# A change to a kernel

A Trainium2 kernel in raw Bass. Each change is traced through the code before it is run; then its result is given, and at the end why.

## The inputs

From the reference program:

~~~python
kernel_name = 'mk_seq_postln_d1_jaxref_r8_093476'
_drawn_inputs = setup_inputs
def setup_inputs(seed: int=0):
    np.random.seed(seed)
    _w = jnp.asarray
    def _L0_attn_setup():
        import jax, jax.numpy as jnp
        import numpy as np
        HIDDEN = 256
        HEADS = 16
        HEAD_DIM = HIDDEN // HEADS
        NEG = -10000000000.0
        key = jax.random.key(seed)
        k1, k2, k3 = jax.random.split(key, 3)
        x = jax.random.normal(k1, (2, 256, HIDDEN), dtype=jnp.float32)
        w_qkv = jax.random.normal(k2, (HIDDEN, 3 * HIDDEN), dtype=jnp.float32) / np.sqrt(HIDDEN)
        w_out = jax.random.normal(k3, (HIDDEN, HIDDEN), dtype=jnp.float32) / np.sqrt(HIDDEN)
        return {'x': x, 'w_qkv': w_qkv, 'w_out': w_out}
    _L0_attn_in = _L0_attn_setup()
    def _L0_ffn_setup():
        import jax, jax.numpy as jnp
        import numpy as np
        NUM_EXPERTS = 32
        TOP_K = 4
        HIDDEN = 256
        INTER = 96
        key = jax.random.key(seed)
        k1, k2, k3, k4 = jax.random.split(key, 4)
        hidden_states = jax.random.normal(k1, (4, 64, HIDDEN), dtype=jnp.float32)
        gate = jax.random.normal(k2, (HIDDEN, NUM_EXPERTS), dtype=jnp.float32) * 0.02
        gate_up_proj = jax.random.normal(k3, (NUM_EXPERTS, HIDDEN, 2 * INTER), dtype=jnp.float32) * 0.02
        down_proj = jax.random.normal(k4, (NUM_EXPERTS, INTER, HIDDEN), dtype=jnp.float32) * 0.02
        return {'hidden_states': hidden_states, 'gate': gate, 'gate_up_proj': gate_up_proj, 'down_proj': down_proj}
    _L0_ffn_in = _L0_ffn_setup()
    _d = {'L0_attn_x': _L0_attn_in['x'], 'L0_attn_w_qkv': _L0_attn_in['w_qkv'], 'L0_attn_w_out': _L0_attn_in['w_out'], 'L0_ffn_gate': _L0_ffn_in['gate'], 'L0_ffn_gate_up_proj': _L0_ffn_in['gate_up_proj'], 'L0_ffn_down_proj': _L0_ffn_in['down_proj']}
    _x0 = _d['L0_attn_x']
    _d['L0_attn_x'] = jax.random.normal(jax.random.fold_in(jax.random.key(seed), 1), (4, 512, 256), dtype=_x0.dtype)
    del _x0
    return _d
def setup_inputs(seed=0):
    import zlib
    import numpy as np
    out = dict(_drawn_inputs(seed))
    spreads = {}
    factors = {'L0_ffn_gate': 8.0, 'L0_ffn_gate_up_proj': 8.0, 'L0_ffn_down_proj': 8.0}
    for name, (base, spread) in spreads.items():
        noise = np.random.default_rng([zlib.crc32(name.encode()), seed]).standard_normal(out[name].shape)
        drawn = base * np.exp(spread * noise) if base else spread * noise
        out[name] = jnp.asarray(drawn.astype(out[name].dtype))
    for name, factor in factors.items():
        out[name] = (out[name] * factor).astype(out[name].dtype)
    return out
~~~

## The kernel

This version passes the check below. Parts that the changes do not touch are left out, as marked.

~~~python
from contextlib import ExitStack
import concourse.bass as bass
from concourse import mybir
ALU = mybir.AluOpType
ACT = mybir.ActivationFunctionType
AX = mybir.AxisListType
F32 = mybir.dt.float32
BF16 = mybir.dt.bfloat16
I32 = mybir.dt.int32
B, S, D = 4, 512, 256
H, HD = 16, 16
NE, FF = 32, 96
NT = B * S // 128
EPS = 1e-5
RG = 3
LAG = 4
NPT = 4
TOPK = 4
HALF = 64
CAP = B * S + 128
ROW = D + 4
NXG = 22
WROW = 4 * FF + D
PE_MASKED = 28
WEIGHTS = ((0, 3, 75), (3, 3, 80), (6, 3, 120), (9, 3, 125), (12, 3, 130), (15, 4, 142), (19, 3, 145), (22, 3, 160),
           (25, 3, 163), (28, 4, 165))
NY = 22
PADDING = 1 << 20
LN_EXP_SET = 6
PAIRS = 8 * B
SPLITS = ((0, 3, 0), (48, 2, 1), (80, 1, 2))
QUADS = PAIRS // 2
PV_TILES = [(0,), (1,), (3, 2)]
EARLY = -(-((B - 1) * S * TOPK - 127 * NE) // 128) // 2 * 2
TILES = EARLY + (B * S * TOPK // HALF + NE - 2 * EARLY) // 2
TOGETHER = 8
ROUNDS = TILES // 2
FILLS = 4
ACT_FILLS = 12
CONSTS = ("ones", "idf1", "idf", "mneg0", "mneg", "idb", "low", "ui1", "ui2", "ui", "iot", "jcol", "ds", "onef",
          "pad0", "pad", "xp0", "v1")
READY = {name: n + 1 for n, name in enumerate(CONSTS)}
MISC = ("xt", "qk", "v", "xg", "wot", "wog", "sendmax", "norm", "att", "proj", "place", "count", "ends", "table",
        "ecount", "eends", "etable")
def make_plan():
    plan = [("inputs",), ("x", 1)]
    rows, placed = [], set()
    agenda = []
    def put(slot, *units):
        agenda.extend((slot, u) for u in units)
        agenda.sort(key=lambda entry: entry[0])
# ... lines 52 to 82 left out
    def run_slot(slot, most):
        due = [entry for entry in agenda if entry[0] <= slot]
        for entry in due:
            if entry[1][0] in MISC:
                if not most:
                    continue
                most -= 1
            agenda.remove(entry)
            follow(slot, entry[1])
# ... lines 92 to 110 left out
    put(15, ("x", 2))
    put(50, ("x", 3))
    put(5, ("small",))
    put(24, ("wot",))
    put(27, ("wog",))
    for b in range(B):
        put(max(5 * (8 * b - 2) + 4, 14), ("xg", b))
# ... lines 118 to 147 left out
    plan += rows
    plan += [("early",)]
    plan += [("rows", B - 1, q, k) for q in range(2) for k in range(TOPK)]
    plan += [("fill", n) for n in range(ACT_FILLS, NE, FILLS)]
    plan += [("count",), ("ends",), ("table",)]
    plan += [("rows", B - 1, q, k) for q in range(2, 4) for k in range(TOPK)]
    return plan
class Steps:
    def __init__(self):
        self.n = 0
    def one(self):
        self.n += 1
        return 1
def build(nc, x, w_qkv, w_out, gate, gup, dwn, out):
    ctx = ExitStack()
    with ctx:
        def sb(name, shape, dt):
            return ctx.enter_context(nc.sbuf_tensor(name, shape, dt))
        def sem(name):
            return ctx.enter_context(nc.semaphore(name))
        base = (nc.sbuf_base + 63) // 64 * 64
# ... lines 169 to 171 left out
        def at(name, shape, dt):
            n = 2 if dt == BF16 else 4
            for d in shape[1:]:
                n *= d
            t = nc.alloc_sbuf_tensor_at(name, shape, dt, offset=place[0])
            place[0] += (n + 63) // 64 * 64
            assert place[0] <= base + region, (name, place[0] - base)
            return t
        X = sb("X", [128, NT, D], F32)
        GT = sb("GT", [128, 2, NE], F32)
        MX = sb("MX", [128, 4, 4, 4], F32)
        NM = sb("NM", [16, 2, 2, 128], BF16)
        ST = sb("ST", [128, NT, 6], F32)
        MV = sb("MV", [128, NT, 2], F32)
        RS = sb("RS", [128, NT], F32)
        RZ = sb("RZ", [128, NT], F32)
        VE = sb("VE", [128, NT], F32)
        idf = sb("idf", [128, 128], F32)
        idb = sb("idb", [128, 128], BF16)
        mneg = sb("mneg", [128, 2, 128], BF16)
        XL = sb("XL", [128, B, 4, NE], F32)
        CS = sb("CS", [128, NE], F32)
        WOT = sb("WOT", [128, 2, D], F32)
        XP = sb("XP", [128, 4, TOPK, ROW], F32)
        LG = sb("LG", [128, 4, NE], F32)
        T8 = sb("T8", [128, 4, 8], F32)
        IX = sb("IX", [128, 4, 8], mybir.dt.uint32)
        IE = sb("IE", [128, 16], F32)
        OH = sb("OH", [128, 16, NE], F32)
        MB = sb("MB", [128, NT, NE], BF16)
        POS = sb("POS", [128, 4, NE], F32)
        BASE = sb("BASE", [128, 2, NE], F32)
        RF = sb("RF", [128, 16], F32)
        RI = sb("RI", [128, 2, 16], I32)
        EW = sb("EW", [128, 2, 4, TOPK], F32)
        SW = sb("SW", [128, 2, 4], F32)
        DS = sb("DS", [128, NT * TOPK], I32)
        iot = sb("iot", [128, NE], F32)
        jcol = sb("jcol", [128, 1], F32)
        ones = sb("ones", [128, 128], BF16)
        low = sb("low", [128, 128], BF16)
        ui = sb("ui", [NE, 3 * NE], BF16)
        onef = sb("onef", [128, 128], F32)
        pad = sb("pad", [128, ROW], F32)
        NC = sb("NC", [NE, 1], F32)
        NI = sb("NI", [NE, 2], I32)
        NB = sb("NB", [NE, 128], BF16)
        EB = sb("EB", [NE, 128], BF16)
        EU = sb("EU", [NE, 3], F32)
        UB = sb("UB", [NE, 128], BF16)
        EN = POS[:, :, :].rearrange("p q n -> p (q n)")
        TF = sb("TF", [128, 8], F32)
        TI = WOT[0:2, 0, 0:2 * (TILES - EARLY)].bitcast(I32)
        ETI = WOT[0:2, 1, 0:EARLY].bitcast(I32)
        FI = sb("FI", [1, NE], I32)
        DM = sb("DM", [1, 1], F32)
        W = at("W", [128, NE * WROW], F32)
        w_end = place[0]
        place[0] = base + 6 * WROW * 4
        XT = at("XT", [128, 2, 2, S], F32)
        WQ = at("WQ", [128, 2, 3 * D], F32)
        PA = at("PA", [128, 2, 3, 512], BF16)
        RE = at("RE", [128, 2, 512], F32)
        QS, KS, V = [None] * RG, [None] * RG, [None] * 2
# ... lines 236 to 243 left out
        PT = at("PT", [128, NPT, 5, 512], F32)
        at_at = place[0]
        AT = at("AT", [128, 2, 512], F32)
        AN = at("AN", [128, 4, D], F32)
        WO = at("WO", [128, 2, D + NE], F32)
        RAW = at("RAW", [128, 2, 512], F32)
        SM = at("SM", [128, 2, 16], F32)
        place[0] = w_end
        XG = at("XG", [128, NXG, ROW], F32)
        XGT = at("XGT", [128, 2, 2, 2, 128], F32)
        SG = at("SG", [128, 2, FF], F32)
        HH = at("HH", [128, 4, FF], F32)
        HT = at("HT", [FF, 2, 2, 128], F32)
        Y = at("Y", [128, NY, D], F32)
        WG = at("WG", [128, 4, 4 * FF], F32)
        WD = at("WD", [128, 4, D], F32)
        assert place[0] <= at_at, "the buffers of the experts end before those of the last chain"
        place[0] = base
        YL = at("YL", [128, NT // 2, 2, TOPK, D], F32)
        DG = at("DG", [128, NT, 128], F32)
        assert place[0] <= w_end, "the diagonals end with the weights"
        PS = ctx.enter_context(nc.psum_tensor("PS", [128, 8, 512], F32))
        SC = nc.dram_tensor("scratch_qk", [2, B, 2, 3, HD, 8, S], BF16)
        XS = nc.dram_tensor("scratch_slots", [NE * CAP + 128, ROW], F32)
        YK = nc.dram_tensor("scratch_y", [B * S * TOPK, D], F32)
# ... lines 269 to 272 left out
        plan = make_plan()
# ... lines 274 to 290 left out
        consts = sem("consts")
# ... lines 292 to 302 left out
        pv_full, raw_out, sum_recip = sem("pv_full"), sem("raw_out"), sem("sum_recip")
        ln_var, ln_rs, ln_bias, ln_out = sem("ln_var"), sem("ln_rs"), sem("ln_bias"), sem("ln_out")
        top_diff, top_exp, top_mask = sem("top_diff"), sem("top_exp"), sem("top_mask")
        row_of, fill_at = sem("row_of"), sem("fill_at")
        xp_row, xp_drain, xp_weight, xp_index = (sem(n) for n in ("xp_row", "xp_drain", "xp_weight", "xp_index"))
        xs_out = [sem(f"xs_out{q}") for q in range(4)]
        fill_out = sem("fill_out")
        tile_at, early_at = sem("tile_at"), sem("early_at")
        dve_step, act_step, pool_step = sem("dve_step"), sem("act_step"), sem("pool_step")
        xg_in = [sem(f"xg_in{r}") for r in range(NXG)]
        xgt_full, xgt_out = sem("xgt_full"), sem("xgt_out")
        gu_full, sg_out, hh_out = sem("gu_full"), sem("sg_out"), sem("hh_out")
        ht_full, ht_out = sem("ht_full"), sem("ht_out")
        y_full, y_out = sem("y_full"), sem("y_out")
# ... lines 317 to 321 left out
        def full(u):
            k, n = bank[u]
            return misc_full[k], n + 1
        def free(u):
            k, n = bank[u]
            return misc_free[k], n + 1
        def wait_misc(e, u):
            k, n = bank[u]
            if n:
                e.wait_ge(misc_free[k], n)
        def wait_const(e, *names):
            e.wait_ge(consts, max(READY[n] for n in names))
        def wait_st_group(e, g):
            if g >= 0:
                e.wait_ge(st_full, 20 * (g + 1))
        def wait_pv(e, p):
            if p >= 0:
                e.wait_ge(pv_full, p // 2 + 1)
        def wait_rows(e, b, q):
            if b:
                e.wait_ge(xs_out[q], 64 * b)
        def wait_all_rows(e):
            for q in range(4):
                e.wait_ge(xs_out[q], 64 * B)
        def pair_scores(u, h0, whole, both, two):
            if u < 2:
                return [(h0 + u, whole, 0)]
            if u < 4:
                return [(h0 + u - 2, both, 0), (h0 + u - 2, 3 - whole, 384)]
            return [(h0, two, 0), (h0 + 1, two, 256)]
        row_starts = {lo: range(lo, min(lo + TOGETHER, end)) for first, end in ((0, EARLY), (EARLY, TILES))
                      for lo in range(first, end, TOGETHER)}
        def table_piece(row, half, tiles):
            table, at = (ETI, 0) if tiles[0] < EARLY else (TI, half * (TILES - EARLY) - EARLY)
            return table[row:row + 1, at + tiles[0]:at + tiles[-1] + 1]
        def rows_landed(j):
            return sum(16 if t < EARLY else 32 for t in range(j % NXG, j + 1, NXG))
        def row_values(engine, row, most=NE * CAP):
            return nc.values_load_multi_w_load_instructions(
                row, engines=[engine], min_val=0, max_val=most,
                skip_runtime_bounds_check_because="counts of rows and experts bound what the tables hold")[1]
        block = ctx.enter_context(nc.Block())
        @block.sync
        def _(e):
            slot = {}
            def load_tile(j):
                if j >= NXG:
                    e.wait_ge(yk_out[(j - NXG) % NY], 16 * ((j - NXG) // NY + 1))
                halves = 1 if j < EARLY else 2
                rows = 128 // halves
                for n in range(halves):
                    if j in row_starts:
                        slot.update(zip([(t, n) for t in row_starts[j]],
                                        row_values(mybir.EngineType.SP, table_piece(0, n, row_starts[j]))))
                    e.dma_start(XG[rows * n:rows * n + rows, j % NXG, :],
                                XS[bass.ds(slot[j, n], rows), :]).then_inc(xg_in[j % NXG], 16)
            for u in plan:
# ... lines 379 to 448 left out
                    wait_pv(e, PAIRS - 1)
                    for j in range(EARLY):
                        load_tile(j)
                elif kind == "fill":
                    n, = a
                    e.wait_ge(fill_at, 1)
                    wait_const(e, "pad")
                    for v in row_values(mybir.EngineType.SP, FI[0:1, n:n + FILLS]):
                        e.dma_start(XS[bass.ds(v, HALF), :], pad[0:HALF, :]).then_inc(fill_out, 16)
            e.wait_ge(tile_at, 3)
            e.wait_ge(spare_in, 16)
            e.wait_ge(fill_out, 16 * NE)
            wait_all_rows(e)
            for j in range(EARLY, TILES):
                load_tile(j)
            for r in range(NY):
                e.wait_ge(yk_out[r], 16 * len(range(r, TILES, NY)))
            for t in range(0, NT, 2):
                for q in range(2):
# ... lines 468 to 473 left out
        def _(e):
            def keep_busy(n):
                for _ in range(n):
                    e.matmul(PS[:, 0, :], idb[:, :], idb[:, :].unsqueeze(1).broadcast_to([128, 4, 128]), start=True,
                             stop=True)
            idle = {("norm", B - 1, 3): 3, ("att", B - 1, 1): 4, ("proj", B - 1, 0): 3, ("place", B - 1): 20,
                    ("ends",): 11, ("table",): 7}
            for u in plan:
# ... lines 482 to 648 left out
                elif kind == "ends":
                    wait_misc(e, u)
                    wait_const(e, "ui")
                    e.wait_ge(tile_at, 1)
                    e.matmul(PS[:, k, 0:3 * NE], NB[:, :], ui[:, :], start=True, stop=True)
                    e.matmul(PS[:, k, 3 * NE:4 * NE], UB[:, :], ui[:, NE:2 * NE], start=True,
                             stop=True).then_inc(done, 1)
                elif kind == "ecount":
                    wait_misc(e, u)
# ... lines 658 to 669 left out
                elif kind == "etable":
                    wait_misc(e, u)
                    e.wait_ge(early_at, 2)
                    e.transpose(PS[0:2, k, 0:128], TF[:, 4:6], idf[:, :]).then_inc(done, 1)
                elif kind == "table":
                    wait_misc(e, u)
                    e.wait_ge(tile_at, 2)
                    e.transpose(PS[0:2, k, 0:128], TF[:, 4:6], idf[:, :]).then_inc(done, 1)
            reg = {}
            def transpose_rows(r):
                if r:
                    e.wait_ge(xgt_out, r)
                for n in range(2):
                    j = 2 * r + n
                    e.wait_ge(xg_in[j % NXG], rows_landed(j))
                    for c in range(2):
                        at = D * n + 128 * c
                        t = e.transpose(PS[:, 0, at:at + 128], XG[:, j % NXG, 128 * c:128 * c + 128], idf[:, :])
                t.then_inc(xgt_full, 1)
            def load_experts(j):
                if j == EARLY:
                    e.wait_ge(tile_at, 3)
                reg.update(zip(row_starts[j], row_values(mybir.EngineType.PE, table_piece(1, 0, row_starts[j]),
                                                         (NE - 1) * WROW)))
# ... lines 694 to 711 left out
            def transpose_hidden(r):
                if r:
                    e.wait_ge(ht_out, r)
                for j in (2 * r, 2 * r + 1):
                    e.wait_ge(hh_out, j + 1)
                    t = e.transpose(PS[0:FF, 1, 128 * (j % 2):128 * (j % 2) + 128], HH[:, j % 4, :], idf[:, :])
                t.then_inc(ht_full, 1)
# ... lines 719 to 760 left out
        def _(e):
            step = Steps()
            def table_set():
                e.add_instruction(mybir.InstLoadActFuncSet(
                    name=nc.get_next_instruction_name(), engine=mybir.EngineType.Activation,
                    act_func_set_id=LN_EXP_SET, ins=[], outs=[]))
            def inverse_deviation(n, t, tiles):
                y = RS[:, t:t + tiles]
                e.wait_ge(ln_var, n)
                e.activation(y, VE[:, t:t + tiles], ACT.Ln).then_inc(act_step, step.one())
                e.wait_ge(act_step, step.n)
                e.activation(y, y, ACT.Exp, scale=-0.5).then_inc(ln_rs, 1)
            def scale_rows(n, t, tiles):
                e.wait_ge(ln_bias, n)
                for q in range(tiles):
                    e.activation(X[:, t + q, :], X[:, t + q, :], ACT.Identity, bias=RZ[:, t + q:t + q + 1],
                                 scale=RS[:, t + q:t + q + 1]).then_inc(ln_out, 1)
# ... lines 778 to 853 left out
            def silu(j):
                e.wait_ge(gu_full, j + 1)
                if j >= 2:
                    e.wait_ge(hh_out, j - 1)
                e.activation(SG[:, j % 2, :], PS[:, 4 + j % 4, 0:FF],
                             ACT.Silu).then_inc(sg_out, 1)
            def hidden_out(r):
                e.wait_ge(ht_full, r + 1)
                if r >= 2:
                    e.wait_ge(y_full, r - 1)
                e.activation(HT[:, r % 2, :, :].rearrange("p n t -> p (n t)"), PS[0:FF, 1, 0:256],
                             ACT.Copy).then_inc(ht_out, 1)
            def results_out(r):
                e.wait_ge(y_full, r + 1)
                for j in (2 * r, 2 * r + 1):
                    if j >= NY:
                        e.wait_ge(yk_out[j % NY], 16 * (j // NY))
                at = 2 * r % NY
                e.activation(Y[:, at:at + 2, :].rearrange("p n d -> p (n d)"), PS[:, 2 + r % 2, :],
                             ACT.Copy).then_inc(y_out, 1)
            reg = {}
            def copy_down(j):
                if j == EARLY:
                    e.wait_ge(tile_at, 3)
                if j in row_starts:
                    reg.update(zip(row_starts[j], row_values(mybir.EngineType.Activation,
                                                             table_piece(1, 1, row_starts[j]), (NE - 1) * WROW)))
                if j >= EARLY + 4:
                    e.wait_ge(y_full, j // 2 - 1)
                e.activation(WD[0:FF, j % 4, :], W[0:FF, bass.ds(reg[j] + 4 * FF, D)], ACT.Copy).then_inc(wd_out, 1)
            def fill(n):
                if n % FILLS == 0:
                    ends.update(zip(range(n, n + FILLS), row_values(mybir.EngineType.Activation, FI[0:1, n:n + FILLS])))
                e.dma_start(XS[bass.ds(ends[n], HALF), :], pad[0:HALF, :]).then_inc(fill_out, 16)
            ends = {}
            e.wait_ge(fill_at, 1)
            wait_const(e, "pad")
            for n in range(FILLS):
                fill(n)
            e.wait_ge(w_in, 48 * kinds["w"])
            for r in range(ROUNDS + 1):
                if r:
# ... lines 896 to 901 left out
                if EARLY <= 2 * r < TILES:
                    copy_down(2 * r)
                    copy_down(2 * r + 1)
                for n in range(FILLS + 2 * r, min(FILLS + 2 * r + 2, ACT_FILLS)):
                    fill(n)
            table_set()
            for t in range(0, NT + 2, 2):
                if t < NT:
# ... lines 910 to 913 left out
        def _(e):
            step = Steps()
            def variance(t, signal, value):
                e.wait_ge(signal, value)
                for q in range(2):
                    e.bn_stats(ST[:, t + q, :], X[:, t + q, :]).then_inc(dve_step, step.one())
                e.wait_ge(dve_step, step.n)
                for q in range(2):
                    e.bn_aggr(MV[:, t + q, :], ST[:, t + q, :]).then_inc(dve_step, step.one())
                e.wait_ge(dve_step, step.n)
                e.tensor_scalar(VE[:, t:t + 2], MV[:, t:t + 2, 1], EPS, None, ALU.add).then_inc(ln_var, 1)
# ... lines 925 to 936 left out
                                       op1=ALU.mult).then_inc(ln_bias, 1)
            weights_step, found = {}, {}
            wait_const(e, "iot")
            e.tensor_scalar(BASE[:, 1, :], iot[:, :], float(CAP), None, ALU.mult).then_inc(dve_step, step.one())
            base_step = step.n
            for u in plan:
                kind, a = u[0], u[1:]
# ... lines 944 to 963 left out
                elif kind == "max":
# ... lines 965 to 967 left out
                    M = MX[:, s % 4, :, :]
# ... lines 969 to 1077 left out
                elif kind == "slots":
                    b, = a
                    e.wait_ge(dve_step, step.n)
                    e.tensor_reduce(RF[:, :], OH[:, :, :], AX.X, ALU.add).then_inc(dve_step, step.one())
                    e.wait_ge(dve_step, step.n)
                    if b >= 2:
                        for q in range(4):
                            e.wait_ge(xs_out[q], 64 * (b - 1))
                    e.tensor_copy(RI[:, b % 2, :], RF[:, :]).then_inc(row_of, 1)
                    if b == B - 1:
                        e.tensor_copy(FI[:, :], BASE[0:1, (B - 1) % 2, :]).then_inc(fill_at, 1)
                elif kind == "rows" and a[2] == 0:
                    b, q, _ = a
                    tt = 4 * b + q
                    if q == 0:
                        e.wait_ge(top_exp, b + 1)
                        e.tensor_reduce(SW[:, b % 2, :], EW[:, b % 2, :, :], AX.X, ALU.add).then_inc(dve_step, step.one())
                        e.wait_ge(dve_step, step.n)
                        e.reciprocal(SW[:, b % 2, :], SW[:, b % 2, :]).then_inc(dve_step, step.one())
# ... lines 1097 to 1105 left out
                elif kind == "count":
# ... lines 1107 to 1110 left out
                                    ALU.logical_shift_right).then_inc(dve_step, step.one())
                    e.wait_ge(dve_step, step.n)
                    e.tensor_tensor(NC[:, 0:1], NI[:, 1:2], EU[:, 2:3], ALU.subtract).then_inc(dve_step, step.one())
                    e.wait_ge(dve_step, step.n)
                    wait_const(e, "ui")
                    e.tensor_scalar(NB[:, :], ones[0:NE, :], NC[:, 0:1], None, ALU.mult).then_inc(tile_at, 1)
                elif kind == "ends":
                    e.wait_ge(*full(u))
                    e.tensor_copy(EN[:, :], PS[:, k, 0:4 * NE]).then_inc(done, 1)
                    e.wait_ge(*free(u))
                    wait_const(e, "onef")
                    tiles, early = EN[:, NE:2 * NE], EN[:, 3 * NE:4 * NE]
                    for n, (ends, sum_of) in enumerate(((0, onef[:, 0:NE]), (0, tiles), (0, early), (2, early))):
                        e.scalar_tensor_tensor(out=OH[:, n, :], in0=EN[:, NE * ends:NE * ends + NE],
                                               scalar=jcol[:, 0:1], in1=sum_of, op0=ALU.is_le, op1=ALU.mult,
                                               accum_out=TF[:, n:n + 1]).then_inc(dve_step, step.one())
                    e.wait_ge(dve_step, step.n)
                    e.scalar_tensor_tensor(out=TF[:, 6:7], in0=jcol[:, :], scalar=TF[:, 1:2], in1=TF[:, 2:3],
                                           op0=ALU.subtract, op1=ALU.subtract).then_inc(dve_step, step.one())
                    e.tensor_scalar(TF[:, 7:8], TF[:, 0:1], float(NE), float(HALF), ALU.is_lt,
                                    ALU.mult).then_inc(dve_step, step.one())
                    e.wait_ge(dve_step, step.n)
                    e.scalar_tensor_tensor(out=TF[:, 6:7], in0=TF[:, 6:7], scalar=TF[:, 3:4], in1=TF[:, 7:8],
                                           op0=ALU.add, op1=ALU.mult).then_inc(dve_step, step.one())
                    e.wait_ge(dve_step, step.n)
                    e.scalar_tensor_tensor(out=TF[:, 4:5], in0=TF[:, 0:1], scalar=float(CAP), in1=TF[:, 6:7],
                                           op0=ALU.mult, op1=ALU.add).then_inc(dve_step, step.one())
                    e.tensor_scalar(TF[:, 5:6], TF[:, 0:1], float(NE - 1), float(WROW), ALU.min,
                                    ALU.mult).then_inc(tile_at, 1)
                elif kind == "ecount":
                    e.wait_ge(*full(u))
                    e.tensor_copy(NI[:, 0:1], PS[0:NE, k, 0:1]).then_inc(done, 1)
                    e.wait_ge(*free(u))
                    e.tensor_scalar(NI[:, 1:2], NI[:, 0:1], 7, None,
# ... lines 1145 to 1150 left out
                elif kind == "eends":
# ... lines 1152 to 1165 left out
                    for n, sum_of in enumerate((onef[:, 0:NE], EN[:, NE:2 * NE])):
                        e.scalar_tensor_tensor(out=OH[:, n, :], in0=EN[:, 0:NE], scalar=jcol[:, 0:1], in1=sum_of,
                                               op0=ALU.is_le, op1=ALU.mult,
                                               accum_out=TF[:, n:n + 1]).then_inc(dve_step, step.one())
                    e.wait_ge(dve_step, step.n)
                    e.scalar_tensor_tensor(out=TF[:, 2:3], in0=jcol[:, :], scalar=TF[:, 1:2], in1=onef[:, 0:1],
                                           op0=ALU.subtract, op1=ALU.mult).then_inc(dve_step, step.one())
                    e.tensor_scalar(TF[:, 3:4], TF[:, 0:1], float(CAP), None,
                                    ALU.mult).then_inc(dve_step, step.one())
                    e.wait_ge(dve_step, step.n)
                    e.scalar_tensor_tensor(out=TF[:, 4:5], in0=TF[:, 2:3], scalar=128.0, in1=TF[:, 3:4],
                                           op0=ALU.mult, op1=ALU.add).then_inc(dve_step, step.one())
                    e.tensor_scalar(TF[:, 5:6], TF[:, 0:1], float(NE - 1), float(WROW), ALU.min,
                                    ALU.mult).then_inc(early_at, 1)
                elif kind == "etable":
                    e.wait_ge(*full(u))
                    e.tensor_copy(ETI, PS[0:2, k, 0:EARLY]).then_inc(done, 1)
                elif kind == "table":
                    e.wait_ge(*full(u))
                    e.tensor_copy(TI.rearrange("p (n j) -> p j n", n=2), PS[0:2, k, 0:2 * (TILES - EARLY)]
                                  .rearrange("p (j n) -> p j n", n=2)).then_inc(tile_at, 1)
            def rows_out(r):
                e.wait_ge(xgt_full, r + 1)
                if r >= 2:
                    e.wait_ge(gu_full, 2 * r - 2)
                e.tensor_copy(XGT[:, r % 2, :, :, :].rearrange("p n c t -> p (n c t)"),
                              PS[:, 0, :]).then_inc(xgt_out, 1)
            def multiply(j):
                r = j // 2
                e.wait_ge(sg_out, j + 1)
                if r >= 2:
                    e.wait_ge(ht_full, r - 1)
                e.scalar_tensor_tensor(out=HH[:, j % 4, :], in0=PS[:, 4 + j % 4, FF:2 * FF],
                                       scalar=XG[:, j % NXG, D:D + 1], in1=SG[:, j % 2, :], op0=ALU.mult,
                                       op1=ALU.mult).then_inc(hh_out, 1)
            reg = {}
            def copy_up(j):
                if j == EARLY:
                    e.wait_ge(tile_at, 3)
                if j in row_starts:
                    reg.update(zip(row_starts[j], row_values(mybir.EngineType.DVE, table_piece(1, 1, row_starts[j]),
                                                             (NE - 1) * WROW)))
                if j >= EARLY + 4:
                    e.wait_ge(gu_full, j - 3)
                e.tensor_copy(WG[:, j % 4, :], W[:, bass.ds(reg[j], 4 * FF)]).then_inc(wg_out, 1)
            e.wait_ge(w_in, 48 * kinds["w"])
            rows_out(0)
            for r in range(ROUNDS):
                if r + 1 < ROUNDS:
                    rows_out(r + 1)
                multiply(2 * r)
                multiply(2 * r + 1)
                if EARLY <= 2 * r + 2 < TILES:
                    copy_up(2 * r + 2)
                    copy_up(2 * r + 3)
            e.wait_ge(y_full, ROUNDS)
            for t in range(NT):
                e.tensor_scalar(DG[:, t, :], idf[:, :], RS[:, t:t + 1], None, ALU.mult).then_inc(diag_out, 1)
            for t in range(0, NT + 2, 2):
                if t < NT:
# ... lines 1226 to 1235 left out
        def _(e):
            def wait_const_before(name):
                e.wait_ge(consts, READY[name])
# ... lines 1239 to 1254 left out
            e.affine_select(out=ui[:, 2 * NE:3 * NE], in_=ones[0:NE, 0:NE], compare_op=ALU.is_gt, fill=0.0, base=0,
                            pattern=[[1, NE]], channel_multiplier=-1).then_inc(consts, 1)
            e.iota(iot[:, :], pattern=[[1, NE]], base=0, channel_multiplier=0,
                   allow_small_or_imprecise_dtypes=True).then_inc(consts, 1)
            e.iota(jcol[:, :], pattern=[[0, 1]], base=0, channel_multiplier=1,
                   allow_small_or_imprecise_dtypes=True).then_inc(consts, 1)
            e.iota(DS[:, :], pattern=[[128 * TOPK, NT], [1, TOPK]], base=0,
                   channel_multiplier=TOPK).then_inc(consts, 1)
            e.memset(onef[:, :], 1.0).then_inc(consts, 1)
            e.memset(pad[:, :], 0.0).then_inc(consts, 1)
            wait_const_before("pad0")
            e.memset(pad[:, D + 1:D + 2].bitcast(I32), PADDING).then_inc(consts, 1)
            e.memset(XP[:, :, :, D + 2:ROW], 0.0).then_inc(consts, 1)
            e.memset(V[0][:, :, :, HD:2 * HD], 1.0)
            e.memset(V[1][:, :, :, HD:2 * HD], 1.0).then_inc(consts, 1)
            for u in plan:
# ... lines 1271 to 1283 left out
                elif kind == "rows":
# ... lines 1285 to 1297 left out
                    e.indirect_dma_start(
                        out=XS[:, :], out_offset=bass.IndirectOffsetOnAxis(
                            ap=RI[:, b % 2, TOPK * q + n:TOPK * q + n + 1], axis=0),
                        in_=XP[:, q, n, :], in_offset=None).then_inc(xs_out[q], 16)
            last_row = e.to_reg(B * S * TOPK - 1)
            for j in range(TILES):
                e.wait_ge(y_out, j // 2 + 1)
                e.indirect_dma_start(
                    out=YK[:, :], out_offset=bass.IndirectOffsetOnAxis(
                        ap=XG[:, j % NXG, D + 1:D + 2].bitcast(I32), axis=0),
                    in_=Y[:, j % NY, :], in_offset=None, bounds_check=last_row,
# ... lines 1309 to 1313 left out
_INS = ['L0_attn_x', 'L0_attn_w_qkv', 'L0_attn_w_out', 'L0_ffn_gate', 'L0_ffn_gate_up_proj', 'L0_ffn_down_proj']
def kernel(**inputs):
# ... lines 1316 to 1321 left out
    for name in _INS:
        a = _np.ascontiguousarray(inputs[name])
        arrays[f"in_{name}_dram"] = a
        args.append(nc.dram_tensor(f"in_{name}_dram", a.shape, _mybir.dt.from_np(a.dtype), kind="ExternalInput").ap())
    args.append(nc.dram_tensor("out_0_dram", (B, S, D), F32, kind="ExternalOutput").ap())
# ... lines 1327 to 1330 left out
~~~

## The check

Each version is built for the chip and then run in the instruction-level simulator with its race detector on. The run must end, and the outputs must be finite and agree with the reference within bounds. A version can fail by a data race, a semaphore race, a deadlock, NaN or inf, wrong values, a read of memory that it has not written, or a refusal by the build. The simulator fills memory that was never written with NaN and refuses most reads of bytes that still belong to an earlier tile.

## Change 1, to the kernel above

~~~diff
--- before.py
+++ after.py
@@ -17,7 +17,7 @@
 NPT = 4
 TOPK = 4
 HALF = 64
-CAP = B * S + 128
+CAP = B * S + HALF
 ROW = D + 4
 NXG = 22
 WROW = 4 * FF + D
@@ -35,9 +35,8 @@
 TILES = EARLY + (B * S * TOPK // HALF + NE - 2 * EARLY) // 2
 TOGETHER = 8
 ROUNDS = TILES // 2
-FILLS = 4
-ACT_FILLS = 12
-CONSTS = ("ones", "idf1", "idf", "mneg0", "mneg", "idb", "low", "ui1", "ui2", "ui", "iot", "jcol", "ds", "onef",
+LEADS = 2
+CONSTS = ("ones", "idf1", "idf", "mneg0", "mneg", "idb", "low", "ui1", "ui2", "ui", "iot", "jcol", "jnext", "within", "ds", "onef",
           "pad0", "pad", "xp0", "v1")
 READY = {name: n + 1 for n, name in enumerate(CONSTS)}
 MISC = ("xt", "qk", "v", "xg", "wot", "wog", "sendmax", "norm", "att", "proj", "place", "count", "ends", "table",
@@ -111,6 +110,8 @@
     put(15, ("x", 2))
     put(50, ("x", 3))
     put(5, ("small",))
+    for n in range(0, NE, LEADS):
+        put(40 + 3 * n, ("lead", n))
     put(24, ("wot",))
     put(27, ("wog",))
     for b in range(B):
@@ -148,7 +149,6 @@
     plan += rows
     plan += [("early",)]
     plan += [("rows", B - 1, q, k) for q in range(2) for k in range(TOPK)]
-    plan += [("fill", n) for n in range(ACT_FILLS, NE, FILLS)]
     plan += [("count",), ("ends",), ("table",)]
     plan += [("rows", B - 1, q, k) for q in range(2, 4) for k in range(TOPK)]
     return plan
@@ -208,6 +208,8 @@
         DS = sb("DS", [128, NT * TOPK], I32)
         iot = sb("iot", [128, NE], F32)
         jcol = sb("jcol", [128, 1], F32)
+        jnext = sb("jnext", [128, 1], F32)
+        within = sb("within", [128, 2], F32)
         ones = sb("ones", [128, 128], BF16)
         low = sb("low", [128, 128], BF16)
         ui = sb("ui", [NE, 3 * NE], BF16)
@@ -219,11 +221,14 @@
         EB = sb("EB", [NE, 128], BF16)
         EU = sb("EU", [NE, 3], F32)
         UB = sb("UB", [NE, 128], BF16)
-        EN = POS[:, :, :].rearrange("p q n -> p (q n)")
-        TF = sb("TF", [128, 8], F32)
+        SN = sb("SN", [NE, 1], F32)
+        SB = sb("SB", [NE, 128], BF16)
+        EN = OH[:, 8:13, :].rearrange("p q n -> p (q n)")
+        TF = sb("TF", [128, 10], F32)
         TI = WOT[0:2, 0, 0:2 * (TILES - EARLY)].bitcast(I32)
+        TW = WOT[:, 1, 128:128 + TILES - EARLY]
+        SD = WOT[:, 1, 192:256].bitcast(BF16)
         ETI = WOT[0:2, 1, 0:EARLY].bitcast(I32)
-        FI = sb("FI", [1, NE], I32)
         DM = sb("DM", [1, 1], F32)
         W = at("W", [128, NE * WROW], F32)
         w_end = place[0]
@@ -303,14 +308,14 @@
         pv_full, raw_out, sum_recip = sem("pv_full"), sem("raw_out"), sem("sum_recip")
         ln_var, ln_rs, ln_bias, ln_out = sem("ln_var"), sem("ln_rs"), sem("ln_bias"), sem("ln_out")
         top_diff, top_exp, top_mask = sem("top_diff"), sem("top_exp"), sem("top_mask")
-        row_of, fill_at = sem("row_of"), sem("fill_at")
+        row_of = sem("row_of")
         xp_row, xp_drain, xp_weight, xp_index = (sem(n) for n in ("xp_row", "xp_drain", "xp_weight", "xp_index"))
         xs_out = [sem(f"xs_out{q}") for q in range(4)]
-        fill_out = sem("fill_out")
-        tile_at, early_at = sem("tile_at"), sem("early_at")
+        lead_in = sem("lead_in")
+        tile_at, early_at, twice_at = sem("tile_at"), sem("early_at"), sem("twice_at")
         dve_step, act_step, pool_step = sem("dve_step"), sem("act_step"), sem("pool_step")
         xg_in = [sem(f"xg_in{r}") for r in range(NXG)]
-        xgt_full, xgt_out = sem("xgt_full"), sem("xgt_out")
+        xgt_full, xgt_out, index_out = sem("xgt_full"), sem("xgt_out"), sem("index_out")
         gu_full, sg_out, hh_out = sem("gu_full"), sem("sg_out"), sem("hh_out")
         ht_full, ht_out = sem("ht_full"), sem("ht_out")
         y_full, y_out = sem("y_full"), sem("y_out")
@@ -449,15 +454,14 @@
                     wait_pv(e, PAIRS - 1)
                     for j in range(EARLY):
                         load_tile(j)
-                elif kind == "fill":
+                elif kind == "lead":
                     n, = a
-                    e.wait_ge(fill_at, 1)
                     wait_const(e, "pad")
-                    for v in row_values(mybir.EngineType.SP, FI[0:1, n:n + FILLS]):
-                        e.dma_start(XS[bass.ds(v, HALF), :], pad[0:HALF, :]).then_inc(fill_out, 16)
+                    e.dma_start(XS[n * CAP:(n + LEADS) * CAP, :].rearrange("(x c) w -> c x w", x=LEADS)[0:HALF],
+                                pad[0:HALF, :].unsqueeze(1).broadcast_to([HALF, LEADS, ROW])).then_inc(lead_in, 16)
             e.wait_ge(tile_at, 3)
             e.wait_ge(spare_in, 16)
-            e.wait_ge(fill_out, 16 * NE)
+            e.wait_ge(lead_in, 16 * NE // LEADS)
             wait_all_rows(e)
             for j in range(EARLY, TILES):
                 load_tile(j)
@@ -651,7 +655,8 @@
                     wait_const(e, "ui")
                     e.wait_ge(tile_at, 1)
                     e.matmul(PS[:, k, 0:3 * NE], NB[:, :], ui[:, :], start=True, stop=True)
-                    e.matmul(PS[:, k, 3 * NE:4 * NE], UB[:, :], ui[:, NE:2 * NE], start=True,
+                    e.matmul(PS[:, k, 3 * NE:4 * NE], UB[:, :], ui[:, NE:2 * NE], start=True, stop=True)
+                    e.matmul(PS[:, k, 4 * NE:5 * NE], SB[:, :], ui[:, NE:2 * NE], start=True,
                              stop=True).then_inc(done, 1)
                 elif kind == "ecount":
                     wait_misc(e, u)
@@ -674,7 +679,9 @@
                 elif kind == "table":
                     wait_misc(e, u)
                     e.wait_ge(tile_at, 2)
-                    e.transpose(PS[0:2, k, 0:128], TF[:, 4:6], idf[:, :]).then_inc(done, 1)
+                    e.transpose(PS[0:2, k, 0:128], TF[:, 4:6], idf[:, :])
+                    e.wait_ge(twice_at, 1)
+                    e.matmul(PS[:, k, 128:256], ones[:, :], SD, start=True, stop=True).then_inc(done, 1)
             reg = {}
             def transpose_rows(r):
                 if r:
@@ -881,15 +888,6 @@
                 if j >= EARLY + 4:
                     e.wait_ge(y_full, j // 2 - 1)
                 e.activation(WD[0:FF, j % 4, :], W[0:FF, bass.ds(reg[j] + 4 * FF, D)], ACT.Copy).then_inc(wd_out, 1)
-            def fill(n):
-                if n % FILLS == 0:
-                    ends.update(zip(range(n, n + FILLS), row_values(mybir.EngineType.Activation, FI[0:1, n:n + FILLS])))
-                e.dma_start(XS[bass.ds(ends[n], HALF), :], pad[0:HALF, :]).then_inc(fill_out, 16)
-            ends = {}
-            e.wait_ge(fill_at, 1)
-            wait_const(e, "pad")
-            for n in range(FILLS):
-                fill(n)
             e.wait_ge(w_in, 48 * kinds["w"])
             for r in range(ROUNDS + 1):
                 if r:
@@ -902,8 +900,6 @@
                 if EARLY <= 2 * r < TILES:
                     copy_down(2 * r)
                     copy_down(2 * r + 1)
-                for n in range(FILLS + 2 * r, min(FILLS + 2 * r + 2, ACT_FILLS)):
-                    fill(n)
             table_set()
             for t in range(0, NT + 2, 2):
                 if t < NT:
@@ -937,7 +933,7 @@
                                        op1=ALU.mult).then_inc(ln_bias, 1)
             weights_step, found = {}, {}
             wait_const(e, "iot")
-            e.tensor_scalar(BASE[:, 1, :], iot[:, :], float(CAP), None, ALU.mult).then_inc(dve_step, step.one())
+            e.tensor_scalar(BASE[:, 1, :], iot[:, :], float(CAP), float(HALF), ALU.mult, ALU.add).then_inc(dve_step, step.one())
             base_step = step.n
             for u in plan:
                 kind, a = u[0], u[1:]
@@ -1084,8 +1080,6 @@
                         for q in range(4):
                             e.wait_ge(xs_out[q], 64 * (b - 1))
                     e.tensor_copy(RI[:, b % 2, :], RF[:, :]).then_inc(row_of, 1)
-                    if b == B - 1:
-                        e.tensor_copy(FI[:, :], BASE[0:1, (B - 1) % 2, :]).then_inc(fill_at, 1)
                 elif kind == "rows" and a[2] == 0:
                     b, q, _ = a
                     tt = 4 * b + q
@@ -1111,32 +1105,44 @@
                                     ALU.logical_shift_right).then_inc(dve_step, step.one())
                     e.wait_ge(dve_step, step.n)
                     e.tensor_tensor(NC[:, 0:1], NI[:, 1:2], EU[:, 2:3], ALU.subtract).then_inc(dve_step, step.one())
+                    e.scalar_tensor_tensor(out=SN[:, :], in0=NI[:, 1:2], scalar=float(HALF), in1=NI[:, 0:1],
+                                           op0=ALU.mult, op1=ALU.subtract).then_inc(dve_step, step.one())
                     e.wait_ge(dve_step, step.n)
                     wait_const(e, "ui")
+                    e.tensor_scalar(SB[:, :], ones[0:NE, :], SN[:, 0:1], float(HALF - 1), ALU.mult,
+                                    ALU.add).then_inc(dve_step, step.one())
+                    e.wait_ge(dve_step, step.n)
                     e.tensor_scalar(NB[:, :], ones[0:NE, :], NC[:, 0:1], None, ALU.mult).then_inc(tile_at, 1)
                 elif kind == "ends":
                     e.wait_ge(*full(u))
-                    e.tensor_copy(EN[:, :], PS[:, k, 0:4 * NE]).then_inc(done, 1)
+                    e.tensor_copy(EN[:, :], PS[:, k, 0:5 * NE]).then_inc(done, 1)
                     e.wait_ge(*free(u))
-                    wait_const(e, "onef")
+                    wait_const(e, "jnext", "onef")
+                    short = EN[:, 4 * NE:5 * NE]
                     tiles, early = EN[:, NE:2 * NE], EN[:, 3 * NE:4 * NE]
                     for n, (ends, sum_of) in enumerate(((0, onef[:, 0:NE]), (0, tiles), (0, early), (2, early))):
                         e.scalar_tensor_tensor(out=OH[:, n, :], in0=EN[:, NE * ends:NE * ends + NE],
                                                scalar=jcol[:, 0:1], in1=sum_of, op0=ALU.is_le, op1=ALU.mult,
                                                accum_out=TF[:, n:n + 1]).then_inc(dve_step, step.one())
+                    e.scalar_tensor_tensor(out=OH[:, 4, :], in0=EN[:, 0:NE], scalar=jnext[:, 0:1], in1=short,
+                                           op0=ALU.is_equal, op1=ALU.mult,
+                                           accum_out=TF[:, 8:9]).then_inc(dve_step, step.one())
                     e.wait_ge(dve_step, step.n)
                     e.scalar_tensor_tensor(out=TF[:, 6:7], in0=jcol[:, :], scalar=TF[:, 1:2], in1=TF[:, 2:3],
                                            op0=ALU.subtract, op1=ALU.subtract).then_inc(dve_step, step.one())
+                    e.scalar_tensor_tensor(out=TF[:, 9:10], in0=TF[:, 0:1], scalar=float(CAP), in1=TF[:, 8:9],
+                                           op0=ALU.mult, op1=ALU.subtract).then_inc(dve_step, step.one())
                     e.tensor_scalar(TF[:, 7:8], TF[:, 0:1], float(NE), float(HALF), ALU.is_lt,
                                     ALU.mult).then_inc(dve_step, step.one())
                     e.wait_ge(dve_step, step.n)
                     e.scalar_tensor_tensor(out=TF[:, 6:7], in0=TF[:, 6:7], scalar=TF[:, 3:4], in1=TF[:, 7:8],
                                            op0=ALU.add, op1=ALU.mult).then_inc(dve_step, step.one())
-                    e.wait_ge(dve_step, step.n)
-                    e.scalar_tensor_tensor(out=TF[:, 4:5], in0=TF[:, 0:1], scalar=float(CAP), in1=TF[:, 6:7],
-                                           op0=ALU.mult, op1=ALU.add).then_inc(dve_step, step.one())
+                    e.tensor_tensor(TF[:, 9:10], TF[:, 9:10], TF[:, 7:8], ALU.add).then_inc(dve_step, step.one())
+                    e.wait_ge(dve_step, step.n)
+                    e.tensor_tensor(TF[:, 4:5], TF[:, 6:7], TF[:, 9:10], ALU.add).then_inc(dve_step, step.one())
                     e.tensor_scalar(TF[:, 5:6], TF[:, 0:1], float(NE - 1), float(WROW), ALU.min,
                                     ALU.mult).then_inc(tile_at, 1)
+                    e.tensor_scalar(SD, idf[:, :], TF[:, 8:9], None, ALU.mult).then_inc(twice_at, 1)
                 elif kind == "ecount":
                     e.wait_ge(*full(u))
                     e.tensor_copy(NI[:, 0:1], PS[0:NE, k, 0:1]).then_inc(done, 1)
@@ -1170,8 +1176,8 @@
                     e.wait_ge(dve_step, step.n)
                     e.scalar_tensor_tensor(out=TF[:, 2:3], in0=jcol[:, :], scalar=TF[:, 1:2], in1=onef[:, 0:1],
                                            op0=ALU.subtract, op1=ALU.mult).then_inc(dve_step, step.one())
-                    e.tensor_scalar(TF[:, 3:4], TF[:, 0:1], float(CAP), None,
-                                    ALU.mult).then_inc(dve_step, step.one())
+                    e.tensor_scalar(TF[:, 3:4], TF[:, 0:1], float(CAP), float(HALF), ALU.mult,
+                                    ALU.add).then_inc(dve_step, step.one())
                     e.wait_ge(dve_step, step.n)
                     e.scalar_tensor_tensor(out=TF[:, 4:5], in0=TF[:, 2:3], scalar=128.0, in1=TF[:, 3:4],
                                            op0=ALU.mult, op1=ALU.add).then_inc(dve_step, step.one())
@@ -1184,12 +1190,24 @@
                     e.wait_ge(*full(u))
                     e.tensor_copy(TI.rearrange("p (n j) -> p j n", n=2), PS[0:2, k, 0:2 * (TILES - EARLY)]
                                   .rearrange("p (j n) -> p j n", n=2)).then_inc(tile_at, 1)
+                    wait_const(e, "within")
+                    twice = PS[:, k, 128:128 + 2 * (TILES - EARLY)].rearrange("p (j n) -> p n j", n=2)
+                    for n in range(2):
+                        e.tensor_scalar(TW[HALF * n:HALF * n + HALF, :], twice[HALF * n:HALF * n + HALF, n, :],
+                                        within[HALF * n:HALF * n + HALF, n:n + 1], float(PADDING), ALU.is_gt,
+                                        ALU.mult).then_inc(twice_at, 1)
             def rows_out(r):
                 e.wait_ge(xgt_full, r + 1)
                 if r >= 2:
                     e.wait_ge(gu_full, 2 * r - 2)
                 e.tensor_copy(XGT[:, r % 2, :, :, :].rearrange("p n c t -> p (n c t)"),
                               PS[:, 0, :]).then_inc(xgt_out, 1)
+            def index_rows(r):
+                if 2 * r == EARLY:
+                    e.wait_ge(twice_at, 3)
+                at, first = 2 * r % NXG, 2 * r - EARLY
+                rows = XG[:, at:at + 2, D + 1:D + 2].bitcast(I32)
+                e.tensor_tensor(rows, rows, TW[:, first:first + 2].unsqueeze(2), ALU.max).then_inc(index_out, 1)
             def multiply(j):
                 r = j // 2
                 e.wait_ge(sg_out, j + 1)
@@ -1215,6 +1233,8 @@
                     rows_out(r + 1)
                 multiply(2 * r)
                 multiply(2 * r + 1)
+                if 2 * r >= EARLY:
+                    index_rows(r)
                 if EARLY <= 2 * r + 2 < TILES:
                     copy_up(2 * r + 2)
                     copy_up(2 * r + 3)
@@ -1257,6 +1277,10 @@
             e.iota(iot[:, :], pattern=[[1, NE]], base=0, channel_multiplier=0,
                    allow_small_or_imprecise_dtypes=True).then_inc(consts, 1)
             e.iota(jcol[:, :], pattern=[[0, 1]], base=0, channel_multiplier=1,
+                   allow_small_or_imprecise_dtypes=True).then_inc(consts, 1)
+            e.iota(jnext[:, :], pattern=[[0, 1]], base=1, channel_multiplier=1,
+                   allow_small_or_imprecise_dtypes=True).then_inc(consts, 1)
+            e.iota(within[:, :], pattern=[[-HALF, 2]], base=0, channel_multiplier=1,
                    allow_small_or_imprecise_dtypes=True).then_inc(consts, 1)
             e.iota(DS[:, :], pattern=[[128 * TOPK, NT], [1, TOPK]], base=0,
                    channel_multiplier=TOPK).then_inc(consts, 1)
@@ -1302,6 +1326,8 @@
             last_row = e.to_reg(B * S * TOPK - 1)
             for j in range(TILES):
                 e.wait_ge(y_out, j // 2 + 1)
+                if j >= EARLY:
+                    e.wait_ge(index_out, (j - EARLY) // 2 + 1)
                 e.indirect_dma_start(
                     out=YK[:, :], out_offset=bass.IndirectOffsetOnAxis(
                         ap=XG[:, j % NXG, D + 1:D + 2].bitcast(I32), axis=0),
~~~

### Trace

1. The diff in order, facts only.
   - `CAP` goes from 2176 to 2112. `FILLS` and `ACT_FILLS` go, and `LEADS = 2` comes. `CONSTS` gains `jnext` and `within`.
   - The plan gains sixteen `("lead", n)` units at slots 40+3n and loses the `fill` units.
   - Buffers: `jnext`, `within`, `SN` and `SB` are new. `TF` gets 10 columns. `EN` moves from `POS` to `OH[:, 8:13]`. `TW` and `SD` lie in `WOT[:, 1, 128:256]`. `FI` is gone.
   - Semaphores: `fill_at` and `fill_out` go; `lead_in`, `twice_at` and `index_out` come.
   - SP writes leads into `XS` and waits on `lead_in`.
   - PE: a third matmul in `ends`, and a matmul into columns 128:256 of bank k in `table`.
   - ACT: the fills and their waits go.
   - DVE: `BASE` starts at +64; `SN`/`SB`; `TF` columns 8 and 9; `SD`; `TW`; `index_rows`.
   - Pool: two iotas, and a wait on `index_out`.

2. Sizes. 3·512·4 = 6144, minus 127·32 = 4064, gives 2080, which rounds up to 17 tiles and down to the even number 16. `EARLY` = 16. `TILES` = 16 + (128+32−32)/2 = 80, so 64 late tiles and 128 half tiles, one per partition of `TF`. `TW` takes 64 floats and `SD` 64 floats, which are 128 bf16. They end at column 256 of `WOT`, and `ETI` uses columns 0:16. No overlap.

3. Constants. Pool emits `iot`, `jcol`, `jnext`, `within`, `ds`, `onef`, `pad0`, `pad`, each with one increment, the same order as `CONSTS`. `within[p, n]` = p − 64n. `wait_const(e, "jnext", "onef")` takes the larger number. Counts agree.

4. Leads. For n = 0, 2, ..., 30 the destination is `XS[n*CAP:(n+2)*CAP]` viewed [2112, 2, 260] and cut to [64, 2, 260]. The source is `pad` broadcast to the same shape. The last slice ends at 32·2112, inside the tensor. Sixteen DMAs give 256, and the wait is `16 * NE // LEADS` = 256. Could a scatter hit the same rows? `BASE` starts at 2112e+64, and at most 2048 rows reach 2112e+2111, just below the next lead. Disjoint, although nothing orders the two writers.

5. Does every late half tile read only written rows? In `count`, `NI[:, 0:1]` is written in omitted lines, where the rounding up would be done. The printed `SN` = 64·`NI1` − `NI0`, then +63, agrees with `NI0` = count+63 and gives 64·ceil(count/64) − count, from 0 to 63, exact in bf16. For count = 70: `NI0` = 133, `NI1` = 2, `SN` = −5, short = 58.
   `TF4` = 2112e + 64 + 64·i − short. The last half tile starts at 64+64−58 = 70 and ends at 134 = 64+70. For count = 10: start 10, end 74, with rows 10..63 from the lead. With expert id 32 the mask makes `TF6` and `TF7` zero and `TF8` is zero, so start = 67584, the spare rows, as allowed by `most`.

6. Can two experts match `jnext` for one j? A zero-tile expert shares the previous end. Then ceil(count/64) equals twice its early tiles, and count is at least the early rows, so count is exactly that multiple of 64 and its short is 0. An expert with count 0 also gives 0. The sum is right.

7. DVE chain in `ends`. `TF0`..`TF3` and `TF8` are followed by a wait; then `TF6`, `TF9` and `TF7`; a wait; `TF6` and `TF9` updated from `TF7`; a wait; `TF4`. Each read-after-write of `TF` has a `dve_step` wait, which matters because the Trainium skill's Vector page says the drain does not make such a read safe. `SB` is completed (`dve_step` waited) before `NB` increments `tile_at`, and PE reads both after `tile_at` ≥ 1.

8. Does `EN` in `OH` destroy live one-hots? `eends` already wrote `OH[:, 0]` and `OH[:, 1]`, and `slots` reduces all sixteen rows at once, so live rows would already be lost there. In `ends` the outputs are rows 0..4 and `EN` rows 8..12. The final `slots` reduction was waited on. The omitted lines of `eends` that fill `EN` cannot be checked for width.

9. PSUM. In `ends` three `start=True` matmuls fill columns 0:96, 96:128 and 128:160. The Trainium skill's PSUM page says the start flag clears bits over the bank and not data, and nothing accumulates here. In `table` the transpose holds columns 0:128 and the matmul 128:256. `done` is on the matmul, and matmuls complete in program order. `SD` is covered by `twice_at` ≥ 1, incremented in `ends`, a unit DVE reaches without needing `table`: no cycle.

10. Who protects bank k while DVE makes `TW`? No increment frees it. `keep_busy` and the next row transposes use bank 0; whether k is 0 is in omitted lines, but the old `TI` copy had the same exposure as the new reads. Banks 4..7 need `xgt_out`, which DVE increments in `rows_out(0)`, issued on its FIFO after the `TW` writes. Bank 1 waits on `hh_out`, later still, and the y banks come after that. The new reads sit behind the same gate.

11. `TW` values. ones·diag(short) puts short_j in column 128+j on every partition. `twice[.., n, t]` is half 2t+n. Partitions 64n..64n+63 test short > p−64n and get 1048576 or 0. That masks exactly the `short` leading rows, already done by the previous half or an early tile, or padding. Outputs, PSUM input and `within` pointer all start at partition 0 or 64, the same quadrant.

12. `index_rows`. First trip r=8: slot 16, columns 0:2, after `twice_at` ≥ 3. r=11: slot 0. Last r=39: 78 % 22 = 12, columns 62:64. The pair never straddles 22. XG landed: `multiply(2r+1)` waits `sg_out` 2r+2, which follows PE matmuls of transposes behind `xg_in`. The maximum of an int32 index and a float is exact below 2^24.
    Pool waits `(j-16)//2+1`: j=16 gives 1, j=79 gives 32, and 32 increments occur. Reloading a slot waits on `yk_out`, which follows Pool's wait. Does DVE need anything from Pool first? The new instruction has no such wait, so no cycle forms.

13. ACT without its fill waits. Its first expert write is `SG` after `gu_full` ≥ 1, which rests on `xgt_out` and so on all of DVE's plan. The dropped order is still implied. `SD` spreads over all partitions of `WOT`, while old tables touched two. The omitted writer (`wot`) and reader (`wog`) are due at slots 24 and 27, long before `ends`.

14. Space. Growth is a few hundred bytes at most (256 for `SB`, minus 128 for `FI`, plus small columns), and the region's size is in omitted lines. Semaphores rise by one net.

15. Forecast: the riskiest new access is the in-place write of the scatter indices in `XG`, closed by Pool's `e.wait_ge(index_out, (j - EARLY) // 2 + 1)`. Arithmetic, coverage of `XS` and counts all close. What remains is the omitted `follow` and `eends` lines. A pass is expected.

Verdict before the run: it passes the check (chance of passing: 84 in 100).

### Result

The version passed the check. It also gave the right result on a Trainium2 chip.

## Why change 1 passed

A near version failed with a data race:

~~~text
RaceCondition: Single-core race (core 0)
WRITE(scratch_y) without proper synchronization with prior op WRITE(scratch_y) that updates yk_out16 to 16, but this WRITE only waited on yk_out16 >= 0. Both are SDMA packets (numbered per (queue, engine) ring, over the whole run, in the order their producers registered them): prior is packet #80 on SWDGE queue 0 (qPoolDynamic) engine 9; current is packet #81 on SWDGE queue 0 (qPoolDynamic) engine 0: different SDMA engines of one queue, and nothing but a waited semaphore orders packets across engines. Remedy: wait the earlier DMA's semaphore before issuing the later one, or keep every packet o [cut]
[cut]
~~~

From that version to this one (the hunks that bear on the fault; 3 others are left out):

~~~diff
--- before.py
+++ after.py
@@ -226,4 +227,6 @@
         TF = sb("TF", [128, 10], F32)
         TI = WOT[0:2, 0, 0:2 * (TILES - EARLY)].bitcast(I32)
+        TW = WOT[:, 1, 128:128 + TILES - EARLY]
+        SD = WOT[:, 1, 192:256].bitcast(BF16)
         ETI = WOT[0:2, 1, 0:EARLY].bitcast(I32)
         DM = sb("DM", [1, 1], F32)
@@ -677,5 +680,7 @@
                     wait_misc(e, u)
                     e.wait_ge(tile_at, 2)
-                    e.transpose(PS[0:2, k, 0:128], TF[:, 4:6], idf[:, :]).then_inc(done, 1)
+                    e.transpose(PS[0:2, k, 0:128], TF[:, 4:6], idf[:, :])
+                    e.wait_ge(twice_at, 1)
+                    e.matmul(PS[:, k, 128:256], ones[:, :], SD, start=True, stop=True).then_inc(done, 1)
             reg = {}
             def transpose_rows(r):
@@ -1138,4 +1143,5 @@
                     e.tensor_scalar(TF[:, 5:6], TF[:, 0:1], float(NE - 1), float(WROW), ALU.min,
                                     ALU.mult).then_inc(tile_at, 1)
+                    e.tensor_scalar(SD, idf[:, :], TF[:, 8:9], None, ALU.mult).then_inc(twice_at, 1)
                 elif kind == "ecount":
                     e.wait_ge(*full(u))
@@ -1185,4 +1191,10 @@
                     e.tensor_copy(TI.rearrange("p (n j) -> p j n", n=2), PS[0:2, k, 0:2 * (TILES - EARLY)]
                                   .rearrange("p (j n) -> p j n", n=2)).then_inc(tile_at, 1)
+                    wait_const(e, "within")
+                    twice = PS[:, k, 128:128 + 2 * (TILES - EARLY)].rearrange("p (j n) -> p n j", n=2)
+                    for n in range(2):
+                        e.tensor_scalar(TW[HALF * n:HALF * n + HALF, :], twice[HALF * n:HALF * n + HALF, n, :],
+                                        within[HALF * n:HALF * n + HALF, n:n + 1], float(PADDING), ALU.is_gt,
+                                        ALU.mult).then_inc(twice_at, 1)
             def rows_out(r):
                 e.wait_ge(xgt_full, r + 1)
@@ -1191,4 +1203,10 @@
                 e.tensor_copy(XGT[:, r % 2, :, :, :].rearrange("p n c t -> p (n c t)"),
                               PS[:, 0, :]).then_inc(xgt_out, 1)
+            def index_rows(r):
+                if 2 * r == EARLY:
+                    e.wait_ge(twice_at, 3)
+                at, first = 2 * r % NXG, 2 * r - EARLY
+                rows = XG[:, at:at + 2, D + 1:D + 2].bitcast(I32)
+                e.tensor_tensor(rows, rows, TW[:, first:first + 2].unsqueeze(2), ALU.max).then_inc(index_out, 1)
             def multiply(j):
                 r = j // 2
@@ -1216,4 +1234,6 @@
                 multiply(2 * r)
                 multiply(2 * r + 1)
+                if 2 * r >= EARLY:
+                    index_rows(r)
                 if EARLY <= 2 * r + 2 < TILES:
                     copy_up(2 * r + 2)
@@ -1261,4 +1281,6 @@
             e.iota(jnext[:, :], pattern=[[0, 1]], base=1, channel_multiplier=1,
                    allow_small_or_imprecise_dtypes=True).then_inc(consts, 1)
+            e.iota(within[:, :], pattern=[[-HALF, 2]], base=0, channel_multiplier=1,
+                   allow_small_or_imprecise_dtypes=True).then_inc(consts, 1)
             e.iota(DS[:, :], pattern=[[128 * TOPK, NT], [1, TOPK]], base=0,
                    channel_multiplier=TOPK).then_inc(consts, 1)
@@ -1305,4 +1327,6 @@
             for j in range(TILES):
                 e.wait_ge(y_out, j // 2 + 1)
+                if j >= EARLY:
+                    e.wait_ge(index_out, (j - EARLY) // 2 + 1)
                 e.indirect_dma_start(
                     out=YK[:, :], out_offset=bass.IndirectOffsetOnAxis(
~~~

The shifted starts make tiles overlap. The last late half tile of an expert begins `short` rows early, so with a count above 64 that is not a multiple of 64 it re-reads rows already handled: for count 70, only the last half tile is moved, so the half tiles cover rows 64..127 and 70..133 of the expert's region, where the real rows are 64..133, and rows 70..127 are read twice. For an expert with early tiles the overlap may fall on an early tile. Each re-read row carries the same `YK` index, so two unordered scatters could write one row of `scratch_y`.

`SD`, the ones matmul and `TW` give 1048576 to partitions with `short` > p−64n. `index_rows` takes `ALU.max` into the index column, and `bounds_check=last_row` (8191) drops those rows. Pool's `e.wait_ge(index_out, (j - EARLY) // 2 + 1)` makes the scatter see the changed indices.

The near version has the shifted starts and `TF[:, 8:9]` but none of `TW`, `index_rows` or this wait. Its message names two `WRITE(scratch_y)`, the prior one updating `yk_out16` to 16, which fits the first late tile, j = 16, since `EARLY` is 16. Which tile issued the second packet is not named; one indirect DMA carries both halves of tile 16, and the packet numbers 80 and 81 are consecutive, so it is likely tile 17. The rule, from the message: only a waited semaphore orders packets across engines.

The trace in hindsight. The forecast was right. Steps 11 and 12 decided it: `TW` masks exactly the repeated leading rows, and 32 increments of `index_out` meet waits from 1 to 32. Step 11 did not say that unmasked repeats could be unordered writes to `YK`, and neither step named `bounds_check=last_row`.

Step 5 rested on left-out lines of `count`, and step 8 on left-out lines of `eends`. Step 10 left bank k open and leaned on the old `TI` copy; the passing run reports no conflict there. Step 14 formed no total, and the build accepted the space. Step 13's left-out uses of `WOT` also raised no race. The correct chip result supports the pass; the near version's chip behaviour is not run.

To carry over. When tile starts are moved back so that tiles overlap, check that every repeated row's scatter index is pushed past a bounds check that drops it, or, where the repeats are in two scatters, that the later one waits for the earlier one's semaphore; and that a scatter whose indices were changed waits until that index write is complete.
